# A change to a kernel

A Trainium2 kernel in raw Bass for eight cores. Each change is traced through the code before it is run; then its result is given, and at the end why.

## The inputs

From the reference program:

~~~python
kernel_name = 'mk_decoder_preln_d2_seqx_r2_6e9c13'
~~~

The reference program's inputs, by name, type and shape, before any split over the cores:

~~~text
x: float32 [8, 100, 512]
ctx_768: float32 [8, 722, 384]
L0_attn_time_decay: float32 [512]
L0_attn_time_first: float32 [512]
L0_attn_w_tk: float32 [512, 512]
L0_attn_w_tv: float32 [512, 512]
L0_attn_w_tr: float32 [512, 512]
L0_attn_w_ck: float32 [512, 2048]
L0_attn_w_cv: float32 [2048, 512]
L0_attn_w_cr: float32 [512, 512]
L0_attn_ln1_g: float32 [512]
L0_attn_ln1_b: float32 [512]
L0_attn_ln2_g: float32 [512]
L0_attn_ln2_b: float32 [512]
L0_attn_mix_k: float32 [1, 1, 512]
L0_attn_mix_v: float32 [1, 1, 512]
L0_attn_mix_r: float32 [1, 1, 512]
L0_attn_cmix_k: float32 [1, 1, 512]
L0_attn_cmix_r: float32 [1, 1, 512]
L0_xattn_Wq: float32 [512, 512]
L0_xattn_bq: float32 [512]
L0_xattn_Wk: float32 [384, 512]
L0_xattn_bk: float32 [512]
L0_xattn_Wv: float32 [384, 512]
L0_xattn_bv: float32 [512]
L0_xattn_Wo: float32 [512, 512]
L0_xattn_bo: float32 [512]
L0_ffn_centroids: float32 [8, 512]
L0_ffn_W1: float32 [8, 512, 2048]
L0_ffn_b1: float32 [8, 2048]
L0_ffn_W2: float32 [8, 2048, 512]
L0_ffn_b2: float32 [8, 512]
L1_attn_weight_q: float32 [512, 512]
L1_attn_weight_k: float32 [512, 512]
L1_attn_weight_v: float32 [512, 512]
L1_attn_theta: float32 [512]
L1_xattn_Wq: float32 [512, 1024]
L1_xattn_Wk: float32 [384, 1024]
L1_xattn_Wv: float32 [384, 1024]
L1_xattn_Wo: float32 [1024, 512]
L1_xattn_bo: float32 [512]
L1_ffn_qweights: int32 [6, 512, 512]
L1_ffn_scales: float32 [6, 512, 32]
L1_ffn_biases: float32 [6, 512]
L1_ffn_lora_a: float32 [6, 32, 512]
L1_ffn_lora_b: float32 [6, 512, 32]
L1_ffn_ln_gamma: float32 [3, 512]
L1_ffn_ln_beta: float32 [3, 512]
~~~

## The kernel

This version passes the check below. Parts that the changes do not touch are left out, as marked.

~~~python
from contextlib import ExitStack
import concourse.bass as bass
from concourse import mybir
from concourse.alu_op_type import AluOpType as ALU
F32, F32R, I32 = mybir.dt.float32, mybir.dt.float32r, mybir.dt.int32
ACT = mybir.ActivationFunctionType
AX = mybir.AxisListType
CORES = 8
P = 128
B, S, C = 8, 100, 512
KC = C // P
NKV, CKV = 722, 384
KX = CKV // P
KH = NKV // 2
KPARTS = (slice(0, KH + KH % 2), slice(KH + KH % 2, NKV))
# ... lines 16 to 22 left out
GROUP, RANK = 16, 32
EPS, NEG_INF, CLAMP = 1e-5, -1e38, 1e4
RING = 7
PAIRS = 3
# ... lines 27 to 43 left out
def stream():
    blocks = [("w", n) for n in ("w_tk", "w_tv", "w_tr")] + [("kv", "Wk")]
    mlp = [("w", ("L0", second, s)) for second, s in mlp_order(1)]
# ... lines 47 to 55 left out
STREAM = stream()
AT = {b: i for i, b in enumerate(STREAM)}
class Steps:
    def __init__(self, eng, sem):
        self.eng, self.sem, self.n = eng, sem, 0
    def __call__(self, ins):
        ins.then_inc(self.sem, 1)
        self.n += 1
    def settle(self):
        self.eng.wait_ge(self.sem, self.n)
class Core:
    def __init__(self, nc, ctx, d):
        self.nc, self.d, self.ctx = nc, d, ctx
        self.sems = {}
        self.ps = ctx.enter_context(nc.psum_tensor("ps", [P, 8, 512], F32))
        sb = lambda n, shape, dt=F32: ctx.enter_context(nc.sbuf_tensor(n, shape, dt))
        self.sb = sb
# ... lines 73 to 91 left out
        self.load = [self.sem(f"block_load{i}") for i in range(RING)]
# ... lines 93 to 98 left out
        self.free = {}
    def shared(self, *all_wanted):
        sets = []
        for wanted in all_wanted:
# ... lines 103 to 107 left out
    def sem(self, name):
        if name not in self.sems:
            self.sems[name] = self.ctx.enter_context(self.nc.semaphore(name))
        return self.sems[name]
    def col(self, name, i=0, n=1):
        return self.par[:, COL[name] + i:COL[name] + i + n]
    def slot(self, b):
        return self.ring[:, b % RING]
    def wait_block(self, eng, b):
        eng.wait_ge(self.load[b % RING], self.loads[b])
    def load_block(self, sp, b):
        if b >= RING:
            sp.wait_ge(*self.free[b - RING])
        kind, what = STREAM[b]
        sem, d = self.load[b % RING], self.d
        if kind == "w":
            sp.dma_start(self.slot(b), d["w"][d["w_at"][what]].rearrange("p (k n) -> p k n", n=C)).then_inc(sem, 16)
        elif kind == "kv":
            sp.dma_start(self.slot(b)[:, 0:KX], d["kv"][d["kv_at"][what]].rearrange("p (k n) -> p k n", n=C)).then_inc(sem, 16)
        elif kind == "q":
            sp.dma_start(self.slot(b).bitcast(I32), d["qw"][what].rearrange("p (k n) -> p k n", n=C)).then_inc(sem, 16)
        else:
            n = P // GROUP
            for k in range(KC):
                part = d["scales"][what, n * k:n * k + n, :].unsqueeze(1).to_broadcast([n, GROUP, C])
                sp.dma_start(self.slot(b)[:, k], part).then_inc(sem, 16)
def spread(cols, n=S):
    return cols.unsqueeze(2).to_broadcast([cols.shape[0], cols.shape[1], n])
def norm(m, dve, own, src, dst, eps=EPS):
# ... lines 137 to 141 left out
    dve.tensor_scalar(m.mv[:, 1:2], m.mv[:, 1:2], eps, None, ALU.add).then_inc(m.sem("norm_var"), 1)
# ... lines 143 to 147 left out
def keep_warm(m, pe, bank, n):
    for _ in range(n):
        pe.matmul(m.ps[:, bank, 0:P], m.ident[:, :], m.ident[:, :], start=True, stop=True)
def to_channels(m, pe, src, bank, chunks=KC):
# ... lines 152 to 154 left out
def turned(m, bank, chunks=KC):
    return m.ps[:, bank, 0:chunks * S].rearrange("p (k s) -> p k s", s=S)
def linear_channels(m, pe, b, src, bank):
    m.wait_block(pe, b)
    for c in range(KC):
        for k in range(KC):
            last = pe.matmul(m.ps[:, bank, c * S:(c + 1) * S], m.slot(b)[:, k, c * P:(c + 1) * P], src[:, k, :],
                             start=k == 0, stop=k == KC - 1)
    return last
def linear_tokens(m, pe, b, src, bank, start=True, stop=True):
    m.wait_block(pe, b)
# ... lines 166 to 190 stand in the diff
        pe.wait_ge(m.sem("tm_ry"), 1)
# ... lines 192 to 202 stand in the diff
        act.wait_ge(m.sem("wkv_diff"), 1)
        act.activation(self.t[:, :, :, :], self.t[:, :, :, :], ACT.Exp).then_inc(m.sem("wkv_exp"), 1)
        act.wait_ge(m.sem("tm_mm"), 2)
        act.activation(self.v[:, :, :], turned(m, 1), ACT.Copy).then_inc(m.sem("tm_v"), 1)
        beside(1)
        act.wait_ge(m.sem("wkv_diff"), 2)
        act.activation(self.qq[:, :, :], self.qq[:, :, :], ACT.Ln).then_inc(m.sem("wkv_exp"), 1)
        beside(2)
# ... lines 211 to 213 left out
        act.activation(self.r[:, :, :], turned(m, 2), ACT.Exp, scale=-1.0).then_inc(m.sem("tm_v"), 1)
# ... lines 215 to 217 left out
        beside(4)
    def vector(self, dve, own):
        m = self.m
        own(dve.memset(self.h[:, :, 0:1], 0.0))
        own(dve.memset(self.mx[:, :, 0:1], NEG_INF))
        own(dve.memset(self.qq[:, :, 0:1], 1.0))
        own(dve.memset(self.aa[:, :, 0:1], 0.0))
        dve.wait_ge(m.sem("x_load"), 16)
        own(norm(m, dve, own, m.x[:, :], m.u[:, :]))
# ... lines 227 to 248 stand in the diff
        own.settle()
        for c in range(KC):
            own(dve.tensor_tensor_scan(mx[:, c, 1:], k_[:, c, :], m.col("time_decay", c).to_broadcast([P, S]), NEG_INF,
                                       ALU.max, ALU.add))
        own.settle()
        own(dve.tensor_tensor(top[:, :, :], mx[:, :, 0:S], k_[:, :, :], ALU.max))
        own.settle()
        own(dve.tensor_tensor(t[:, 0], mx[:, :, 0:S], top[:, :, :], ALU.subtract))
        own(dve.tensor_tensor(t[:, 1], k_[:, :, :], top[:, :, :], ALU.subtract))
# ... lines 258 to 294 left out
        own.settle()
        own(dve.reciprocal(top[:, :, :], top[:, :, :]))
        own(dve.tensor_tensor(f[:, 0], f[:, 0], f[:, 1], ALU.add))
        own.settle()
        dve.wait_ge(m.sem("tm_mm"), 3)
        dve.tensor_tensor(self.a[:, 0], f[:, 0], top[:, :, :], ALU.mult).then_inc(m.sem("tm_ry"), 1)
        dve.wait_ge(m.sem("tm_back"), 1)
        own(dve.tensor_tensor(m.u[:, :], m.ps[0:S, 3, :], m.u[:, :], ALU.add))
# ... lines 303 to 324 stand in the diff
    def high(self, act, i, part=slice(0, KC)):
# ... lines 326 to 344 stand in the diff
                                 stop=stop and k == KC - 1 and b == 1)
        return last
    def tensor(self, pe, beside):
        m, n = self.m, self.n
        for s in range(-2, n + self.lag - 2):
            if s + 2 < n:
                t = s + 2
                if t >= 2:
                    pe.wait_ge(self.sem("evac"), t - 1)
                self.product(pe, self.A_BANK + t % 2, m.xp, self.index[0, t], True, True).then_inc(self.sem("a_mm"), 1)
            if 0 <= s + 1 < n:
                t = s + 1
                pe.wait_ge(self.sem("evac"), t + 1)
                if t >= 2:
                    pe.wait_ge(self.sem("hb"), t - 1)
                to_channels(m, pe, self.hs[:, t % 2], self.T_BANK + t % 2).then_inc(self.sem("turn"), 1)
            beside(s)
            b = s - self.lag + 2
            if b >= 0:
                e, j = divmod(b, NJ)
                pe.wait_ge(self.sem("h_low"), b + 1)
                if j == 0 and e >= 2:
# ... lines 367 to 411 stand in the diff
        done = PAIRS
        def bias(t):
            dve.wait_ge(self.sem("turn"), t + 1)
            if t >= 2:
# ... lines 416 to 442 stand in the diff
            if s != 1 and done < blocks:
                self.low(dve, done)
                done += 1
            if s != 0 and t < n:
                bias(t)
            if s >= 0 and done < blocks:
# ... lines 449 to 455 stand in the diff
        finish(self.experts - 1)
    def gpsimd(self, pool, own, beside):
        for t in range(self.n):
            if t in self.fast:
                continue
            pool.wait_ge(self.sem("hg"), t + 1)
            if t >= 2:
                pool.wait_ge(self.sem("b_mm"), t - 1)
            own(pool.tensor_copy(self.hp[:, t % 2, 0], self.hg[:, t % 2]))
            own.settle()
            pool.tensor_tensor(self.hp[:, t % 2, 1], self.hg[:, t % 2], self.hp[:, t % 2, 0].bitcast(F32),
                               ALU.subtract).then_inc(self.sem("h_low"), 1)
            beside(t)
def split_tokens_scalar(m, act, src, ready, name):
    act.wait_ge(*ready)
    act.activation(m.xp[:, 0], src, ACT.Copy).then_inc(m.sem(f"{name}_x_high"), 1)
# ... lines 472 to 483 stand in the diff
        m.free[self.cr] = (m.sem("cm_cr"), 1)
    def tensor(self, pe, ahead):
        m = self.m
        pe.wait_ge(m.sem("cm_norm"), 1)
        to_channels(m, pe, m.xn, 3).then_inc(m.sem("cm_turn"), 1)
        ahead(pe)
# ... lines 490 to 540 stand in the diff
            own(dve.reciprocal(self.gate, self.gate))
            own.settle()
        def finish(e):
            dve.wait_ge(m.sem("L0_b_mm"), NJ)
            own(dve.tensor_tensor(self.t[:, :], m.ps[0:S, WideMLP.Y_BANK, :], self.gate, ALU.mult))
            own.settle()
            own(dve.tensor_tensor(m.x[:, :], m.x[:, :], self.t[:, :], ALU.add))
            own.settle()
        self.mlp.vector(dve, finish, gate)
class KeysValues:
    def __init__(self, m, name, D, wk, wv, kt, vv, bias, banks, high=None):
        self.banks, self.highs = banks, high
        self.m, self.name, self.D, self.kt, self.vv, self.bias = m, name, D, kt, vv, bias
        self.w = wk + wv
        KG = 2 * KC
        self.groups = [("k", i, i, g) for i in range(len(wk)) for g in range(KG)]
        self.keys = len(self.groups)
        self.groups += [("v", i, len(wk) + i, r) for i in range(len(wv)) for r in range(KVC)]
        self.done = [max(g + 1 for g, group in enumerate(self.groups) if group[2] == b) for b in range(len(self.w))]
        for b, block in enumerate(self.w):
            m.free[block] = (m.sem(f"{name}_kv_mm"), self.done[b])
# ... lines 562 to 565 left out
    def high(self, act, b):
        m = self.m
        m.wait_block(act, self.w[b])
        if b >= 2:
            act.wait_ge(m.sem(f"{self.name}_kv_mm"), self.done[b - 2])
        act.activation(self.highs[:, b % 2], m.slot(self.w[b])[:, 0:KX], ACT.Copy).then_inc(m.sem(f"{self.name}_w_high"), 1)
    def low(self, dve, b):
        m = self.m
        dve.wait_ge(m.sem(f"{self.name}_w_high"), b + 1)
        dve.tensor_tensor(m.ring_low[:, self.w[b] % RING, 0:KX], m.slot(self.w[b])[:, 0:KX], self.highs[:, b % 2].bitcast(F32),
                          ALU.subtract).then_inc(m.sem(f"{self.name}_w_low"), 1)
    def tensor(self, pe, lo, hi):
# ... lines 578 to 582 left out
        for g in range(lo, hi):
            what, i, b, j = self.groups[g]
# ... lines 585 to 587 left out
            bank = self.banks[g % n]
# ... lines 589 to 598 left out
            for k in range(KX):
                for pw, pc in passes:
                    first, final = k == 0 and (pw, pc) == passes[0], k == KX - 1 and (pw, pc) == passes[-1]
                    if what == "k":
                        n, c = divmod(j, KC)
                        part = KPARTS[n]
# ... lines 605 to 610 left out
    def scalar(self, act, lo, hi):
        m = self.m
        for g in range(lo, hi):
            what, i, _, j = self.groups[g]
            act.wait_ge(m.sem(f"{self.name}_kv_mm"), g + 1)
            bank = self.banks[g % len(self.banks)]
            if what == "k":
                n, c = divmod(j, KC)
                part = KPARTS[n]
                to, of = self.kt[:, i * KC + c, part], m.ps[:, bank, 0:part.stop - part.start]
                if self.bias:
                    ins = act.activation(to, of, ACT.Identity, bias=m.col("bk", c))
                else:
                    ins = act.activation(to, of, ACT.Copy)
            else:
                if g == self.keys:
                    act.wait_ge(m.sem(f"{self.name}_pad"), 1)
                hs, n = C // self.D, self.rows(j)
                ins = act.activation(self.vv[0:n, j, i * hs:(i + 1) * hs, :],
                                     m.ps[0:n, bank, :].rearrange("p (h d) -> p h d", d=self.D), ACT.Copy)
            ins.then_inc(m.sem(f"{self.name}_kv"), 1)
    def vector_pad(self, dve):
        dve.memset(self.vv[:, KVC - 1], 0.0).then_inc(self.m.sem(f"{self.name}_pad"), 1)
class Attention:
    S_BANK, T_BANK, O_BANK = 0, 4, 6
    LAG_T, LAG_O = 3, 4
    def __init__(self, m, name, D, kv, clip, pick):
        self.m, self.name, self.D, self.kv, self.clip, self.pick = m, name, D, kv, clip, pick
        self.parts = H * D // C
    def sem(self, n):
        return self.m.sem(f"{self.name}_{n}")
# ... lines 642 to 648 left out
    def tensor(self, pe, fill):
# ... lines 650 to 660 left out
        def turn(h):
# ... lines 662 to 669 left out
            last.then_inc(self.sem("turn"), 1)
# ... lines 671 to 677 left out
        pe.wait_ge(self.sem("kv"), self.kv.keys)
        for i in range(H + self.LAG_O):
# ... lines 680 to 683 left out
            if i == self.LAG_T:
                pe.wait_ge(self.sem("kv"), len(self.kv.groups))
# ... lines 686 to 688 left out
            if i == H + self.LAG_O - 1:
# ... lines 690 to 693 left out
                pe.transpose(m.ps[0:H, self.T_BANK, 0:S], m.rec[:, :], m.ident[0:S, 0:S]).then_inc(self.sem("rec_turn"), 1)
# ... lines 695 to 703 left out
    def scalar(self, act, extra=None):
        m = self.m
        def evac(h):
            act.wait_ge(self.sem("turn"), h + 1)
            if h >= 2:
                act.wait_ge(self.sem("o_mm"), h - 1)
            act.activation(m.pt[:, h % 2].rearrange("p (n k) s -> p n (k s)", n=2),
                           m.ps[:, self.turn_bank(h):self.turn_bank(h) + 2, 0:3 * S], ACT.Copy).then_inc(self.sem("pt"), 1)
# ... lines 712 to 717 left out
                    act.wait_ge(self.sem("turn"), i - PROBS + 1)
# ... lines 719 to 729 left out
            act.activation(m.spread[:, i * KC:(i + 1) * KC], turned(m, self.S_BANK + i), ACT.Copy).then_inc(self.sem("spread"), 1)
    def vector(self, dve, own, extra=None):
# ... lines 732 to 748 left out
        def evac(h):
            dve.wait_ge(self.sem("turn"), h + 1)
            if h >= 2:
                dve.wait_ge(self.sem("o_mm"), h - 1)
            dve.tensor_copy(m.pt[:, h % 2].rearrange("p (n k) s -> p n (k s)", n=2),
                            m.ps[:, self.turn_bank(h):self.turn_bank(h) + 2, 0:3 * S]).then_inc(self.sem("pt"), 1)
# ... lines 755 to 769 left out
        for i in range(self.parts):
            dve.wait_ge(self.sem("spread"), i + 1)
            part = slice(i * KC, (i + 1) * KC)
            ins = dve.tensor_tensor(m.ot[:, part], turned(m, self.O_BANK + i), m.spread[:, part], ALU.mult)
            if self.clip:
                own(ins)
                own.settle()
                ins = dve.tensor_tensor(m.ot[:, part], m.ot[:, part], spread(m.col("bv", 0, KC)), ALU.add)
            ins.then_inc(self.sem("ot"), 1)
class CrossAttention:
    def __init__(self, m, name, D, wq, wo, kv, biases, pick):
        self.m, self.name, self.D, self.wq, self.wo, self.biases = m, name, D, wq, wo, biases
        self.core = Attention(m, name, D, kv, biases, pick)
        self.parts = len(wq)
        for i in range(self.parts):
            m.free[wq[i]] = (self.sem("q_mm"), i + 1)
            m.free[wo[i]] = (self.sem("out_mm"), i + 1)
    def sem(self, n):
        return self.m.sem(f"{self.name}_{n}")
# ... lines 789 to 795 left out
            pe.wait_ge(self.sem("kv"), self.core.kv.last_use(Attention.O_BANK + i))
# ... lines 797 to 802 left out
    def scalar(self, act, fill, extra):
        m = self.m
        act.wait_ge(self.sem("x_turn"), 1)
        act.activation(m.xt[:, :, :], turned(m, 3), ACT.Copy).then_inc(self.sem("xt"), 1)
        fill()
        self.core.scalar(act, extra)
    def vector(self, dve, own, extra=None):
# ... lines 810 to 827 left out
class Experts:
    def __init__(self, m, sb, mlp):
        self.m, self.mlp = m, mlp
        self.cen = sb("cen", [P, KC, E])
        self.b2 = sb("b2", [E, C])
        self.before = sb("before", [S, E, E])
        self.sc, self.rank = (sb(n, [S, E]) for n in ("gate_sc", "gate_rank"))
        self.cmp, self.eq = (sb(n, [S, E, E]) for n in ("gate_cmp", "gate_eq"))
        self.den = sb("gate_den", [S, 1])
        self.gt = sb("gate_t", [E, S])
# ... lines 838 to 841 left out
        sp.dma_start(self.before[:, :, :], m.d["before"]).then_inc(m.sem("gate_load"), 16)
# ... lines 843 to 861 left out
    def scalar(self, act):
        m = self.m
        split_tokens_scalar(m, act, turned(m, 3), (m.sem("moe_x_turn"), 1), "moe")
        act.activation(m.xt[:, :, :], turned(m, 3), ACT.Copy).then_inc(m.sem("moe_xt"), 1)
        act.wait_ge(m.sem("gate_mm"), 1)
        act.activation(self.sc[:, :], m.ps[0:S, 7, 0:E], ACT.Exp, scale=-1.0).then_inc(m.sem("gate_exp"), 1)
        act.wait_ge(m.sem("a_exp"), H)
        act.activation(m.nmax[:, 0], m.low_clamp[:, :], ACT.Gelu)
        self.mlp.scalar(act)
    def gpsimd(self, pool, own, beside):
        self.mlp.gpsimd(pool, own, beside)
    def gpsimd_ahead(self, pool):
        for i in range(PAIRS):
            self.mlp.low(pool, i)
    def vector(self, dve, own, at_end):
# ... lines 877 to 881 left out
        def step(ins):
# ... lines 883 to 907 left out
        def finish(e):
            if e == E - 1:
                at_end()
            dve.wait_ge(m.sem("moe_b_mm"), NJ * (e + 1))
            if e > 0:
                dve.wait_ge(m.sem("moe_y"), e)
            dve.scalar_tensor_tensor(m.x[:, :], m.ps[0:S, WideMLP.Y_BANK + e % 2, :], rank[:, e:e + 1], m.x[:, :],
                                     ALU.mult, ALU.add).then_inc(m.sem("moe_y"), 1)
        self.mlp.vector(dve, finish, biases)
        dve.wait_ge(m.sem("moe_y"), E)
class Retention:
    def __init__(self, m, sb, q, k):
        self.m, self.q, self.k = m, q, k
        self.theta = sb("theta", [P, KC])
        self.decay = sb("decay", [S, S])
        self.st = sb("ret_s", [S, S])
        self.blocks = [AT["w", n] for n in ("rq", "rk", "rv")]
        for i, b in enumerate(self.blocks):
            m.free[b] = (m.sem("ret_mm"), i + 1)
    def sync(self, sp):
        sp.dma_start(self.decay[:, :], self.m.d["decay"]).then_inc(self.m.sem("decay_load"), 16)
    def tensor(self, pe, between):
# ... lines 930 to 937 left out
        linear_tokens(m, pe, self.blocks[2], m.xt, 2).then_inc(m.sem("ret_mm"), 1)
# ... lines 939 to 948 left out
    def scalar(self, act, between):
        m = self.m
        act.activation(self.theta[:, :], m.col("theta", 0, KC), ACT.Exp, scale=0.0).then_inc(m.sem("ret_theta"), 1)
        between(0)
        act.wait_ge(m.sem("ret_turn"), 1)
        act.activation(m.xt[:, :, :], turned(m, 3), ACT.Copy).then_inc(m.sem("ret_xt"), 1)
        between(1)
        act.wait_ge(m.sem("ret_mm"), 3)
        act.activation(m.o[:, 0:C], m.ps[0:S, 2, :], ACT.Copy).then_inc(m.sem("ret_v"), 1)
    def vector(self, dve, own, after_norm):
# ... lines 959 to 962 left out
        for i, to in enumerate((self.q, self.k)):
            dve.wait_ge(m.sem("ret_mm"), i + 1)
            dve.tensor_tensor(to[:, :, :], turned(m, i), spread(self.theta[:, :]), ALU.mult).then_inc(m.sem("ret_qk"), 1)
        dve.wait_ge(m.sem("decay_load"), 16)
        dve.wait_ge(m.sem("ret_s_mm"), 1)
        dve.tensor_tensor(self.st[:, :], m.ps[0:S, 3, 0:S], self.decay[:, :], ALU.mult).then_inc(m.sem("ret_s"), 1)
# ... lines 969 to 971 left out
class Quantised:
    HALF = 7.5
    Y_BANK, Z_BANK, T_BANK, WARM_BANK = 0, 2, 3, 7
    def __init__(self, m, la, lb, z):
        self.m, self.la, self.lb, self.z = m, la, lb, z
        self.q = [AT["q", i] for i in range(LAYERS)]
        self.s = [AT["scale", i] for i in range(LAYERS)]
        for i in range(LAYERS):
            m.free[self.q[i]] = (m.sem("f_mm"), i + 1)
            m.free[self.s[i]] = (m.sem("f_weight"), i + 1)
    def sync(self, sp):
        m = self.m
        sp.wait_ge(m.sem("a_out_mm"), 1)
        sp.wait_ge(m.sem("moe_b_mm"), E * NJ)
        sp.dma_start(self.la[:, :, :, :], m.d["lora_a"]).then_inc(m.sem("lora_load"), 16)
        sp.dma_start(self.lb[:, :, :], m.d["lora_b"]).then_inc(m.sem("lora_load"), 16)
    def weight(self, dve, i, part=slice(0, KC)):
# ... lines 989 to 993 left out
        ins = dve.scalar_tensor_tensor(q, q.bitcast(I32), 7.5, m.slot(self.s[i])[:, part], ALU.subtract, ALU.mult)
        if part.stop == KC:
            ins.then_inc(m.sem("f_weight"), 1)
    def tensor(self, pe):
        m = self.m
        pe.wait_ge(m.sem("lora_load"), 32)
        for i in range(LAYERS):
            even, bank = i % 2 == 0, self.Y_BANK + i % 2
            if even:
# ... lines 1003 to 1005 left out
                to_channels(m, pe, m.xn if i == 0 else m.u, self.T_BANK).then_inc(m.sem("f_turn"), 1)
                keep_warm(m, pe, self.WARM_BANK, 3)
                pe.wait_ge(m.sem("f_xt"), i // 2 + 1)
            else:
                keep_warm(m, pe, self.WARM_BANK, 10)
                pe.wait_ge(m.sem("f_norm"), i // 2 + 1)
                to_channels(m, pe, m.xn, self.T_BANK).then_inc(m.sem("f_turn"), 1)
# ... lines 1013 to 1025 left out
            pe.matmul(m.ps[0:S, bank, :], self.z[:, :], self.lb[:, i, :], start=False, stop=True).then_inc(m.sem("f_mm"), 1)
    def scalar(self, act):
        m = self.m
        for i in range(LAYERS):
            act.wait_ge(m.sem("f_turn"), i + 1)
            if i % 2 == 0:
                act.activation(m.xt[:, :, :], turned(m, self.T_BANK), ACT.Copy).then_inc(m.sem("f_xt"), 1)
            else:
                for k in range(KC):
                    g = (i // 2) * KC + k
                    act.activation(m.xt[:, k, :], m.ps[:, self.T_BANK, k * S:(k + 1) * S], ACT.Gelu, scale=m.col("gamma", g),
                                   bias=m.col("beta", g)).then_inc(m.sem("f_gelu"), 1)
            act.wait_ge(m.sem("f_z_mm"), i + 1)
            act.activation(self.z[0:RANK, :], m.ps[0:RANK, self.Z_BANK, 0:S], ACT.Copy).then_inc(m.sem("f_z"), 1)
    def vector(self, dve, own):
# ... lines 1041 to 1044 left out
        dve.tensor_scalar(self.lb[:, :, :], self.lb[:, :, :], self.HALF, None, ALU.mult).then_inc(m.sem("f_lora"), 1)
# ... lines 1046 to 1048 left out
        for i in range(LAYERS):
            bank = m.ps[0:S, self.Y_BANK + i % 2, :]
# ... lines 1051 to 1053 left out
            if i % 2 == 0:
                norm(m, dve, own, bank, m.xn[:, :], EPS * self.HALF ** 2).then_inc(m.sem("f_norm"), 1)
# ... lines 1056 to 1058 left out
            elif i < LAYERS - 1:
                dve.scalar_tensor_tensor(m.u[:, :], bank, 1 / self.HALF, m.u[:, :], ALU.mult, ALU.add).then_inc(m.sem("f_h"), 1)
                dve.wait_ge(m.sem("f_h"), i // 2 + 2)
            else:
                dve.scalar_tensor_tensor(m.x[:, :], bank, 1 / self.HALF, m.x[:, :], ALU.mult, ALU.add).then_inc(m.sem("f_out"), 1)
def build(nc, d):
    with ExitStack() as ctx:
        m = Core(nc, ctx, d)
        sb = m.sb
        (pairs,), (kt1, vv1) = m.shared([("pairs", [P, PAIRS, 2, KC, C], F32R)],
                                      [("kt1", [P, 2 * KC, NKV], F32), ("vv1", [P, KVC, H, 64], F32)])
# ... lines 1070 to 1075 left out
        mixes, (m.ot, m.qh), (m.o, ret_q, ret_k) = m.shared(
            [(n, [P, 3, KC, S], F32) for n in ("tm_a", "tm_b")],
            [("ot", [P, 2 * KC, S], F32), ("qh", [P, H, S], F32)],
            [("o", [S, C], F32), ("ret_q", [P, KC, S], F32), ("ret_k", [P, KC, S], F32)])
        hidden, (kv_high, la) = m.shared([("hs", [S, 2, C], F32), ("hb", [P, 2, KC, S], F32), ("hg", [P, 2, KC, S], F32),
                                       ("hp", [P, 2, 2, KC, S], F32R)],
                                      [("kv_high", [P, 2, KX, C], F32R), ("la", [P, LAYERS, KC, RANK], F32)])
        m.spread = m.qh
# ... lines 1084 to 1090 stand in the diff
        ret = Retention(m, sb, ret_q, ret_k)
        kv1 = KeysValues(m, "b", 64, [AT["kv", f"xWk{i}"] for i in range(2)], [AT["kv", f"xWv{i}"] for i in range(2)], kt1, vv1, False, (6, 7, 4, 5), kv_high)
        x1 = CrossAttention(m, "b", 64, [AT["w", f"xWq{i}"] for i in range(2)], [AT["w", f"xWo{i}"] for i in range(2)], kv1, False, pick)
        ffn = Quantised(m, la, lb, z)
        HALVES = slice(0, KC // 2), slice(KC // 2, KC)
        N0, N1 = len(kv0.groups), len(kv1.groups)
        CUTS = (0, 3, 4, 6, 8, N1 - 4)
        def heads_load(sp, i):
            sp.dma_start(m.bo_row[:, :], d["bo"][i:i + 1].to_broadcast([S, C])).then_inc(m.sem(f"bo_load{i}"), 16)
            sp.dma_start(pick[:, 0:(i + 1) * KC], d[f"pick{i}"]).then_inc(m.sem(f"pick_load{i}"), 16)
        with nc.Block() as block:
            @block.sync
            def _(sp):
# ... lines 1104 to 1117 stand in the diff
                after = AT["kv", "xWv1"]
                for b in range(RING, len(STREAM)):
                    m.load_block(sp, b)
                    if b == after:
                        sp.wait_ge(m.sem("a_out_mm"), 1)
                        heads_load(sp, 1)
                        ffn.sync(sp)
                sp.wait_ge(m.sem("f_out"), 1)
                sp.dma_start(d["out"], m.x[:, :]).then_inc(m.sem("store"), 16)
# ... lines 1127 to 1136 stand in the diff
                keep_warm(m, pe, 7, 12)
                moe.tensor(pe)
                pe.wait_ge(m.sem("moe_y"), E - 1)
                ret.tensor(pe, lambda pe, i: kv1.tensor(pe, CUTS[i], CUTS[i + 1]))
                x1.tensor(pe, lambda i: kv1.tensor(pe, *((N1 - 4, N1 - 2), (N1 - 2, N1))[i]))
                keep_warm(m, pe, ffn.WARM_BANK, 12)
                ffn.tensor(pe)
# ... lines 1144 to 1159 stand in the diff
                    if 4 <= i < 4 + 4 * PAIRS and i % 4 < 2:
                        moe.mlp.high(act, i // 4 - 1, HALVES[i % 2])
                tm.scalar(act, beside_scans)
                cmix.scalar(act, lambda: kv0.scalar(act, 9, 11))
                kv0.scalar(act, 11, N0 - 1)
# ... lines 1165 to 1176 left out
                kv1.high(act, 3)
                kv1.scalar(act, kv1.done[1], N1 - 4)
                x1.scalar(act, lambda: kv1.scalar(act, N1 - 4, N1 - 2), lambda i: kv1.scalar(act, N1 - 2, N1) if i == 1 else None)
                ffn.scalar(act)
            @block.gpsimd
            def _(pool):
                own = Steps(pool, m.sem("pool_own"))
                pool.memset(m.power[:, :], -0.5).then_inc(m.sem("power"), 1)
# ... lines 1185 to 1194 stand in the diff
                moe.gpsimd_ahead(pool)
                inverse_deviation(m, pool, 5)
                def split_context(t):
                    k, low = divmod(t - 4, 2)
                    if not 0 <= k < KX:
                        return
                    if low:
                        own.settle()
# ... lines 1203 to 1233 left out
def kernel(**inputs):
# ... lines 1235 to 1242 left out
    L0, X0, F0, R1, X1, F1 = "L0_attn_", "L0_xattn_", "L0_ffn_", "L1_attn_", "L1_xattn_", "L1_ffn_"
# ... lines 1244 to 1250 left out
    for i in range(2):
        part = slice(i * C, (i + 1) * C)
        named |= {f"x{n}{i}": a[X1 + n][:, part] for n in ("Wq", "Wk", "Wv")} | {f"xWo{i}": a[X1 + "Wo"][part]}
    def block(what):
# ... lines 1255 to 1258 left out
        part = slice(j * C, (j + 1) * C)
        first, last = (a[L0 + "w_ck"], a[L0 + "w_cv"]) if name == "L0" else (a[F0 + "W1"][e], a[F0 + "W2"][e])
# ... lines 1261 to 1284 left out
    own = [{"x": np.ascontiguousarray(a["x"][c]),
            "ctx": np.ascontiguousarray(a["ctx_768"][c].reshape(NKV, KX, P).transpose(2, 1, 0))} for c in range(CORES)]
# ... lines 1287 to 1294 left out
~~~

## The check

Each version is built for the chip and then run in the instruction-level simulator with its race detector on. The run must end, and the outputs must be finite and agree with the reference within bounds. A version can fail by a data race, a semaphore race, a deadlock, NaN or inf, wrong values, a read of memory that it has not written, or a refusal by the build. The simulator fills memory that was never written with NaN and refuses most reads of bytes that still belong to an earlier tile. The race detector takes semaphore waits and drains, with what follows from them, as order. Queue order serves between TensorE's matmuls and transposes, except in the row-tile case below; on another engine it does not order a compute instruction's write after an earlier compute instruction's read, whatever the distance. It also counts as data races, when nothing orders them, two engines on one PSUM bank and 32-partition quadrant, reads included; two matmuls from different row tiles of one tiling mode into one bank and quadrant; and two Pool instructions in which different Q7 cores both read or both write the same 16 partitions, the cores being counted from each operand's start partition. A wait on an engine's compute instruction covers its earlier compute instructions. Most reads of SBUF or PSUM bytes last written under another tensor's name are refused, padding included.

## Change 1, to the kernel above

~~~diff
--- before.py
+++ after.py
@@ -166,25 +166,31 @@
     for k in range(KC):
         last = pe.matmul(m.ps[0:S, bank, :], src[:, k, :], m.slot(b)[:, k, :], start=start and k == 0, stop=stop and k == KC - 1)
     return last
+def mix_tokens(m, dve, own, h, step, wanted, done):
+    own.settle()
+    own(dve.tensor_tensor(step, h[:, :, 1:], h[:, :, 0:S], ALU.subtract))
+    own.settle()
+    for to, mix in wanted:
+        for k in range(KC):
+            dve.scalar_tensor_tensor(to[:, k], step[:, k], m.col(mix, k), h[:, k, 0:S], ALU.mult, ALU.add).then_inc(m.sem(done), 1)
 class TimeMix:
     def __init__(self, m, sb, mixes, state):
         self.m = m
         self.h = sb("tm_h", [P, KC, S + 1])
-        self.keep = sb("tm_keep", [P, 3, KC])
         self.a, self.b = mixes
         self.k, self.v, self.r, self.mx, self.qq, self.aa, self.t, self.f, self.top = state
         self.blocks = [AT["w", n] for n in ("w_tk", "w_tv", "w_tr")]
         for i, b in enumerate(self.blocks):
             m.free[b] = (m.sem("tm_mm"), i + 1)
-    def tensor(self, pe, beside):
+    def tensor(self, pe):
         m = self.m
         pe.wait_ge(m.sem("const_load"), 16)
         keep_warm(m, pe, 7, 8)
         pe.wait_ge(m.sem("tm_norm"), 1)
         to_channels(m, pe, m.xn, 3).then_inc(m.sem("tm_turn"), 1)
-        beside()
+        keep_warm(m, pe, 7, 12)
         for i, b in enumerate(self.blocks):
-            pe.wait_ge(m.sem("tm_mixed"), i + 1)
+            pe.wait_ge(m.sem("tm_mixed"), KC * (i + 1))
             linear_channels(m, pe, b, self.a[:, i], i).then_inc(m.sem("tm_mm"), 1)
     def tensor_back(self, pe):
         m = self.m
@@ -192,11 +198,6 @@
         for k in range(KC):
             last = pe.transpose(m.ps[0:S, 3, k * P:(k + 1) * P], self.a[:, 0, k, :], m.ident[:, :])
         last.then_inc(m.sem("tm_back"), 1)
-    def gpsimd(self, pool):
-        m = self.m
-        pool.wait_ge(m.sem("tm_h"), 1)
-        for i in range(3):
-            pool.tensor_tensor(self.b[:, i], self.h[:, :, 0:S], spread(self.keep[:, i]), ALU.mult).then_inc(m.sem("tm_old"), 1)
     def scalar(self, act, beside):
         m = self.m
         beside(0)
@@ -227,22 +228,12 @@
         own.settle()
         norm(m, dve, own, m.u[:, :], m.xn[:, :]).then_inc(m.sem("tm_norm"), 1)
         dve.wait_ge(m.sem("param_load"), 16)
-        own(dve.tensor_scalar(self.keep[:, :, :], m.col("mix_k", 0, 3 * KC).rearrange("p (i k) -> p i k", k=KC), -1.0, 1.0,
-                              ALU.mult, ALU.add))
         dve.wait_ge(m.sem("tm_turn"), 1)
         for k in range(KC):
-            ins = dve.tensor_scalar(self.h[:, k, 1:], m.ps[:, 3, k * S:(k + 1) * S], m.col("ln1_g", k), m.col("ln1_b", k),
-                                    ALU.mult, ALU.add)
-            if k < KC - 1:
-                own(ins)
-        own.settle()
-        ins.then_inc(m.sem("tm_h"), 1)
-        dve.wait_ge(m.sem("tm_h"), 1)
-        for i, n in enumerate(("mix_k", "mix_v", "mix_r")):
-            own(dve.tensor_tensor(self.a[:, i], self.h[:, :, 1:], spread(m.col(n, 0, KC)), ALU.mult))
-            own.settle()
-            dve.wait_ge(m.sem("tm_old"), i + 1)
-            dve.tensor_tensor(self.a[:, i], self.a[:, i], self.b[:, i], ALU.add).then_inc(m.sem("tm_mixed"), 1)
+            own(dve.tensor_scalar(self.h[:, k, 1:], m.ps[:, 3, k * S:(k + 1) * S], m.col("ln1_g", k), m.col("ln1_b", k),
+                                  ALU.mult, ALU.add))
+        mix_tokens(m, dve, own, self.h, self.b[:, 0], [(self.a[:, i], n) for i, n in enumerate(("mix_k", "mix_v", "mix_r"))],
+                   "tm_mixed")
         k_, t, f, mx, qq, aa, top = self.k, self.t, self.f, self.mx, self.qq, self.aa, self.top
         dve.wait_ge(m.sem("tm_mm"), 1)
         own(dve.tensor_copy(k_[:, :, :], turned(m, 0)))
@@ -303,22 +294,27 @@
         own.settle()
 class WideMLP:
     A_BANK, T_BANK, Y_BANK = 0, 2, 4
-    def __init__(self, m, name, experts, pairs, bufs, relu):
-        self.m, self.name, self.experts, self.pairs, self.relu = m, name, experts, pairs, relu
+    def __init__(self, m, name, experts, pairs, bufs, relu, plain=None):
+        self.m, self.name, self.experts, self.pairs, self.relu, self.plain = m, name, experts, pairs, relu, plain
         self.n = experts * NJ
+        self.whole = 2 if relu else 0
         self.fast = list(range(self.n)) if relu else [0, self.n - 2, self.n - 1]
         self.lag = 2 if relu else 3
-        self.early, self.late = ((-1, 1), (0,)) if relu else ((), ())
         self.order = mlp_order(experts)
         self.index = {o: i for i, o in enumerate(self.order)}
         self.raw = [AT["w", (name, second, s)] for second, s in self.order]
         self.hs, self.hb, self.hg, self.hp = bufs
         for i, b in enumerate(self.raw):
-            m.free[b] = (self.sem(f"w_low{i % PAIRS}"), i // PAIRS + 1)
+            m.free[b] = (self.sem("a_mm"), i + 1) if i < self.whole else self.split(i)
     def sem(self, n):
         return self.m.sem(f"{self.name}_{n}")
     def hidden(self, t):
         return (self.hb if self.relu else self.hg)[:, t % 2]
+    def split(self, i, what="low"):
+        n, at = divmod(i - self.whole, PAIRS)
+        return self.sem(f"w_{what}{at}"), n + 1
+    def pair(self, i):
+        return self.pairs[:, (i - self.whole) % PAIRS]
     def used(self, i):
         second, s = self.order[i]
         return (self.sem("b_mm") if second else self.sem("a_mm")), s + 1
@@ -326,19 +322,23 @@
         m = self.m
         if part.start == 0:
             m.wait_block(act, self.raw[i])
-            if i >= PAIRS:
+            if i >= PAIRS + self.whole:
                 act.wait_ge(*self.used(i - PAIRS))
-        ins = act.activation(self.pairs[:, i % PAIRS, 0, part], m.slot(self.raw[i])[:, part], ACT.Copy)
+        ins = act.activation(self.pair(i)[:, 0, part], m.slot(self.raw[i])[:, part], ACT.Copy)
         if part.stop == KC:
-            ins.then_inc(self.sem(f"w_high{i % PAIRS}"), 1)
+            ins.then_inc(self.split(i, "high")[0], 1)
     def low(self, eng, i):
         m = self.m
-        eng.wait_ge(self.sem(f"w_high{i % PAIRS}"), i // PAIRS + 1)
-        eng.tensor_tensor(self.pairs[:, i % PAIRS, 1], m.slot(self.raw[i]), self.pairs[:, i % PAIRS, 0].bitcast(F32),
-                          ALU.subtract).then_inc(self.sem(f"w_low{i % PAIRS}"), 1)
+        eng.wait_ge(*self.split(i, "high"))
+        eng.tensor_tensor(self.pair(i)[:, 1], m.slot(self.raw[i]), self.pair(i)[:, 0].bitcast(F32),
+                          ALU.subtract).then_inc(self.split(i)[0], 1)
     def product(self, pe, bank, src, i, start, stop):
-        pe.wait_ge(self.sem(f"w_low{i % PAIRS}"), i // PAIRS + 1)
-        w = self.pairs[:, i % PAIRS]
+        if i < self.whole:
+            return linear_tokens(self.m, pe, self.raw[i], self.plain, bank, start, stop)
+        if i == self.whole:
+            pe.wait_ge(self.m.sem(f"{self.name}_x_low"), 1)
+        pe.wait_ge(*self.split(i))
+        w = self.pair(i)
         for k in range(KC):
             for a, b in ((0, 0), (1, 0), (0, 1)):
                 last = pe.matmul(self.m.ps[0:S, bank, :], src[:, a, k, :], w[:, b, k, :], start=start and k == 0 and a == b,
@@ -367,45 +367,49 @@
                     pe.wait_ge(self.sem("y"), e - 1)
                 self.product(pe, self.Y_BANK + e % 2, self.hp[:, b % 2], self.index[1, b], j == 0, j == NJ - 1
                              ).then_inc(self.sem("b_mm"), 1)
-    def scalar(self, act, between=None):
-        m, n = self.m, self.n
+    def evac(self, act, t):
+        m = self.m
+        act.wait_ge(self.sem("a_mm"), t + 1)
+        if t >= 2:
+            act.wait_ge(self.sem("turn"), t - 1)
+        act.activation(self.hs[:, t % 2], m.ps[0:S, self.A_BANK + t % 2, :], ACT.Relu if self.relu else ACT.Copy
+                       ).then_inc(self.sem("evac"), 1)
+    def activate(self, act, t):
+        m = self.m
+        if t >= 2:
+            act.wait_ge(self.sem("h_low"), t - 1)
+        if self.relu:
+            act.wait_ge(self.sem("turn"), t + 1)
+            act.activation(self.hb[:, t % 2], turned(m, self.T_BANK + t % 2), ACT.Square).then_inc(self.sem("hb"), 1)
+        else:
+            act.wait_ge(self.sem("hb"), t + 1)
+            act.activation(self.hg[:, t % 2], self.hb[:, t % 2], ACT.Gelu).then_inc(self.sem("hg"), 1)
+        if t in self.fast:
+            if t >= 2:
+                act.wait_ge(self.sem("b_mm"), t - 1)
+            act.wait_ge(self.sem("hb" if self.relu else "hg"), t + 1)
+            act.activation(self.hp[:, t % 2, 0], self.hidden(t), ACT.Copy).then_inc(self.sem("h_high"), 1)
+    def split_vector(self, dve, t):
+        dve.wait_ge(self.sem("h_high"), self.fast.index(t) + 1)
+        if t > 0:
+            dve.wait_ge(self.sem("h_low"), t)
+        dve.tensor_tensor(self.hp[:, t % 2, 1], self.hidden(t), self.hp[:, t % 2, 0].bitcast(F32),
+                          ALU.subtract).then_inc(self.sem("h_low"), 1)
+    def scalar(self, act):
+        n = self.n
         blocks = len(self.order)
         done = PAIRS
-        def evac(t):
-            act.wait_ge(self.sem("a_mm"), t + 1)
-            if t >= 2:
-                act.wait_ge(self.sem("turn"), t - 1)
-            act.activation(self.hs[:, t % 2], m.ps[0:S, self.A_BANK + t % 2, :], ACT.Relu if self.relu else ACT.Copy).then_inc(self.sem("evac"), 1)
-        def activate(t):
-            if t >= 2:
-                act.wait_ge(self.sem("h_low"), t - 1)
-            if self.relu:
-                act.wait_ge(self.sem("turn"), t + 1)
-                act.activation(self.hb[:, t % 2], turned(m, self.T_BANK + t % 2), ACT.Square).then_inc(self.sem("hb"), 1)
-            else:
-                act.wait_ge(self.sem("hb"), t + 1)
-                act.activation(self.hg[:, t % 2], self.hb[:, t % 2], ACT.Gelu).then_inc(self.sem("hg"), 1)
-            if t in self.fast:
-                if t >= 2:
-                    act.wait_ge(self.sem("b_mm"), t - 1)
-                act.wait_ge(self.sem("hb" if self.relu else "hg"), t + 1)
-                act.activation(self.hp[:, t % 2, 0], self.hidden(t), ACT.Copy).then_inc(self.sem("h_high"), 1)
         for s in range(-2, n):
-            if s >= -1 and s not in self.late and (self.relu or s != 1) and done < blocks:
+            if s >= -1 and s != 1 and done < blocks:
                 self.high(act, done)
                 done += 1
             if s + 2 < n:
-                evac(s + 2)
-            if s >= 0 and s not in self.early and done < blocks:
+                self.evac(act, s + 2)
+            if s >= 0 and done < blocks:
                 self.high(act, done)
                 done += 1
             if 0 <= s + 1 < n:
-                activate(s + 1)
-            if s in self.early and done < blocks:
-                self.high(act, done)
-                done += 1
-            if s == -1 and between:
-                between()
+                self.activate(act, s + 1)
     def vector(self, dve, finish, beside):
         m, n = self.m, self.n
         blocks = len(self.order)
@@ -416,27 +420,7 @@
                 dve.wait_ge(self.sem("hg"), t - 1)
             dve.tensor_tensor(self.hb[:, t % 2], turned(m, self.T_BANK + t % 2), spread(m.col("b1", t * KC, KC)),
                               ALU.add).then_inc(self.sem("hb"), 1)
-        def split(t):
-            dve.wait_ge(self.sem("h_high"), self.fast.index(t) + 1)
-            if t > 0:
-                dve.wait_ge(self.sem("h_low"), t)
-            dve.tensor_tensor(self.hp[:, t % 2, 1], self.hidden(t), self.hp[:, t % 2, 0].bitcast(F32),
-                              ALU.subtract).then_inc(self.sem("h_low"), 1)
-        for s in range(-2, n if self.relu else -2):
-            t = s + 1
-            if s >= -1 and s not in self.late and done < blocks:
-                self.low(dve, done)
-                done += 1
-            if s in self.late and done < blocks:
-                self.low(dve, done)
-                done += 1
-            if t in self.fast:
-                split(t)
-            if (s >= 0 and s not in self.late or s in self.early) and done < blocks:
-                self.low(dve, done)
-                done += 1
-            beside(s)
-        for s in range(-1, -1 if self.relu else n):
+        for s in range(-1, n):
             t = s + 1
             if s == 0:
                 bias(t)
@@ -449,7 +433,7 @@
                 self.low(dve, done)
                 done += 1
             if t in self.fast:
-                split(t)
+                self.split_vector(dve, t)
             beside(s)
             if s > NJ and s % NJ == 1:
                 finish(s // NJ - 1)
@@ -472,12 +456,39 @@
 def split_tokens_vector(m, dve, src, name):
     dve.wait_ge(m.sem(f"{name}_x_high"), 1)
     dve.tensor_tensor(m.xp[:, 1], src, m.xp[:, 0].bitcast(F32), ALU.subtract).then_inc(m.sem(f"{name}_x_low"), 1)
+class NarrowMLP(WideMLP):
+    def scalar(self, act, gate):
+        self.evac(act, 0)
+        self.high(act, 4)
+        self.evac(act, 1)
+        self.activate(act, 0)
+        gate()
+        self.evac(act, 2)
+        self.high(act, 5)
+        self.activate(act, 1)
+        self.high(act, 6)
+        self.evac(act, 3)
+        self.activate(act, 2)
+        self.high(act, 7)
+        self.activate(act, 3)
+    def vector(self, dve, finish, gate):
+        self.low(dve, 2)
+        self.low(dve, 3)
+        self.low(dve, 4)
+        self.split_vector(dve, 0)
+        gate()
+        self.low(dve, 5)
+        self.split_vector(dve, 1)
+        self.low(dve, 6)
+        self.split_vector(dve, 2)
+        self.low(dve, 7)
+        self.split_vector(dve, 3)
+        finish(0)
 class ChannelMix:
     GATE_BANK = 5
     def __init__(self, m, sb, tm, mlp):
         self.m, self.mlp = m, mlp
         self.h, self.a, self.b = tm.h, tm.a, tm.b
-        self.keep = sb("cm_keep", [P, 2, KC])
         self.gate = m.o[:, 0:C]
         self.t = m.xn
         self.cr = AT["w", "w_cr"]
@@ -490,51 +501,31 @@
         def gate(s):
             if s != -1:
                 return
-            pe.wait_ge(m.sem("cm_mixed"), 2)
+            pe.wait_ge(m.sem("cm_mixed"), 2 * KC)
             linear_tokens(m, pe, self.cr, self.a[:, 2], self.GATE_BANK).then_inc(m.sem("cm_cr"), 1)
-        pe.wait_ge(m.sem("L0_x_low"), 1)
+        pe.wait_ge(m.sem("cm_mixed"), KC)
         self.mlp.tensor(pe, gate)
-    def gpsimd_ahead(self, pool):
-        for i in range(PAIRS - 1):
-            self.mlp.low(pool, i)
-    def gpsimd(self, pool):
-        m = self.m
-        pool.wait_ge(m.sem("cm_h"), 1)
-        for i in range(2):
-            pool.tensor_tensor(self.b[:, 1 + i], self.h[:, :, 0:S], spread(self.keep[:, i]), ALU.mult).then_inc(m.sem("cm_old"), 1)
-        self.mlp.low(pool, PAIRS - 1)
     def scalar(self, act, ahead):
         m = self.m
-        split_tokens_scalar(m, act, self.a[:, 1], (m.sem("cm_mixed"), 1), "L0")
+        split_tokens_scalar(m, act, self.a[:, 1], (m.sem("cm_mixed"), KC), "L0")
         ahead()
         def gate():
             act.wait_ge(m.sem("cm_cr"), 1)
+            act.wait_ge(m.sem("L0_x_low"), 1)
             act.activation(self.gate, m.ps[0:S, self.GATE_BANK, :], ACT.Exp, scale=-1.0).then_inc(m.sem("cm_exp"), 1)
         self.mlp.scalar(act, gate)
     def vector(self, dve, own):
         m = self.m
         norm(m, dve, own, m.u[:, :], m.xn[:, :]).then_inc(m.sem("cm_norm"), 1)
-        own(dve.tensor_scalar(self.keep[:, :, :], m.col("cmix_k", 0, 2 * KC).rearrange("p (i k) -> p i k", k=KC), -1.0, 1.0,
-                              ALU.mult, ALU.add))
         own(dve.tensor_tensor(m.x[:, :], m.x[:, :], m.u[:, :], ALU.add))
         dve.wait_ge(m.sem("cm_turn"), 1)
         for k in range(KC):
-            ins = dve.tensor_scalar(self.h[:, k, 1:], m.ps[:, 3, k * S:(k + 1) * S], m.col("ln2_g", k), m.col("ln2_b", k),
-                                    ALU.mult, ALU.add)
-            if k < KC - 1:
-                own(ins)
-        own.settle()
-        ins.then_inc(m.sem("cm_h"), 1)
-        dve.wait_ge(m.sem("cm_h"), 1)
-        for i, n in enumerate(("cmix_k", "cmix_r")):
-            own(dve.tensor_tensor(self.a[:, 1 + i], self.h[:, :, 1:], spread(m.col(n, 0, KC)), ALU.mult))
-            own.settle()
-            dve.wait_ge(m.sem("cm_old"), i + 1)
-            dve.tensor_tensor(self.a[:, 1 + i], self.a[:, 1 + i], self.b[:, 1 + i], ALU.add).then_inc(m.sem("cm_mixed"), 1)
+            own(dve.tensor_scalar(self.h[:, k, 1:], m.ps[:, 3, k * S:(k + 1) * S], m.col("ln2_g", k), m.col("ln2_b", k),
+                                  ALU.mult, ALU.add))
+        mix_tokens(m, dve, own, self.h, self.b[:, 0], [(self.a[:, 1 + i], n) for i, n in enumerate(("cmix_k", "cmix_r"))],
+                   "cm_mixed")
         split_tokens_vector(m, dve, self.a[:, 1], "L0")
-        def gate(s):
-            if s != -1:
-                return
+        def gate():
             dve.wait_ge(m.sem("cm_exp"), 1)
             own(dve.tensor_scalar(self.gate, self.gate, 1.0, None, ALU.add))
             own.settle()
@@ -1084,7 +1075,7 @@
         pick = sb("pick", [H, 2 * KC, P])
         z = sb("z", [RANK + 1, S])
         tm = TimeMix(m, sb, mixes, state)
-        cmix = ChannelMix(m, sb, tm, WideMLP(m, "L0", 1, pairs, hidden, True))
+        cmix = ChannelMix(m, sb, tm, NarrowMLP(m, "L0", 1, pairs, hidden, True, mixes[0][:, 1]))
         kv0 = KeysValues(m, "a", 32, [AT["kv", "Wk"]], [AT["kv", "Wv"]], kt0, vv0, True, (6, 5, 7))
         x0 = CrossAttention(m, "a", 32, [AT["w", "Wq"]], [AT["w", "Wo"]], kv0, True, pick)
         moe = Experts(m, sb, WideMLP(m, "moe", E, pairs, hidden, False))
@@ -1104,14 +1095,14 @@
                 sp.dma_start(m.x[:, :], d["x"]).then_inc(m.sem("x_load"), 16)
                 sp.dma_start(m.ident[:, :], d["ident"]).then_inc(m.sem("const_load"), 16)
                 sp.dma_start(m.par[:, :], d["params"]).then_inc(m.sem("param_load"), 16)
+                m.load_block(sp, AT["w", "w_tk"])
+                m.load_block(sp, AT["w", "w_tv"])
                 sp.dma_start(m.ctx_t[:, :, KPARTS[0]], d["ctx"][:, :, KPARTS[0]]).then_inc(m.sem("ctx_load0"), 16)
-                first = AT["kv", "Wk"]
-                m.load_block(sp, first)
-                m.load_block(sp, AT["w", "w_tk"])
+                m.load_block(sp, AT["kv", "Wk"])
+                m.load_block(sp, AT["w", "w_tr"])
                 sp.dma_start(m.ctx_t[:, :, KPARTS[1]], d["ctx"][:, :, KPARTS[1]]).then_inc(m.sem("ctx_load1"), 16)
-                for b in range(RING):
-                    if b not in (first, AT["w", "w_tk"]):
-                        m.load_block(sp, b)
+                for b in range(AT["kv", "Wk"] + 1, RING):
+                    m.load_block(sp, b)
                 heads_load(sp, 0)
                 moe.sync(sp)
                 ret.sync(sp)
@@ -1127,10 +1118,10 @@
                 sp.wait_ge(m.sem("store"), 16)
             @block.tensor
             def _(pe):
-                tm.tensor(pe, lambda: kv0.tensor(pe, 0, 2))
-                kv0.tensor(pe, 2, 8)
+                tm.tensor(pe)
+                kv0.tensor(pe, 0, 7)
                 tm.tensor_back(pe)
-                kv0.tensor(pe, 8, 9)
+                kv0.tensor(pe, 7, 9)
                 cmix.tensor(pe, lambda pe: kv0.tensor(pe, 9, 11))
                 kv0.tensor(pe, 11, N0 - 1)
                 x0.tensor(pe, lambda i: kv0.tensor(pe, *((N0 - 1, N0 - 1), (N0 - 1, N0))[i]))
@@ -1144,16 +1135,14 @@
             @block.scalar
             def _(act):
                 def beside_scans(i):
-                    if i == 0:
-                        kv0.scalar(act, 0, 2)
-                    if i == 2:
-                        cmix.mlp.high(act, 0)
+                    if i == 3:
+                        kv0.scalar(act, 0, 1)
                     if i == 4:
-                        kv0.scalar(act, 2, 4)
-                        cmix.mlp.high(act, 1)
-                        kv0.scalar(act, 4, 8)
+                        kv0.scalar(act, 1, 3)
                         cmix.mlp.high(act, 2)
-                        kv0.scalar(act, 8, 9)
+                        kv0.scalar(act, 3, 5)
+                        cmix.mlp.high(act, 3)
+                        kv0.scalar(act, 5, 9)
                 def beside_heads(i):
                     if i == 1:
                         kv0.scalar(act, N0 - 1, N0)
@@ -1185,10 +1174,7 @@
                 pool.wait_ge(m.sem("power"), 1)
                 inverse_deviation(m, pool, 1)
                 inverse_deviation(m, pool, 2)
-                tm.gpsimd(pool)
-                cmix.gpsimd_ahead(pool)
                 inverse_deviation(m, pool, 3)
-                cmix.gpsimd(pool)
                 pool.wait_ge(m.sem("tm_back"), 1)
                 pool.memset(m.pr[:, :, NKV:], 0.0).then_inc(m.sem("probs_pad"), 1)
                 inverse_deviation(m, pool, 4)
~~~

### Trace

1. Hunks in order.
- `mix_tokens` is new. It uses `b[:, 0]` as the difference and signals once per chunk.
- TimeMix: `keep`, the Pool method, `tm_h` and `tm_old` go; `tm_mixed` waits become `KC * (i + 1)`; `keep_warm(m, pe, 7, 12)` replaces two kv groups.
- WideMLP: `plain`, `whole`, `split`, `pair`, a new `m.free`, and the raw fp32 path in `product`. Its closures `evac`, `activate` and `split` become methods (`split` as `split_vector`).
- NarrowMLP: unrolled ScalarE and VectorE schedules.
- ChannelMix: per-chunk `cm_mixed`, an `L0_x_low` wait in `gate`, and no Pool work.
- build: `mixes[0][:, 1]` as `plain`; new load order; kv0 cuts 0-7, 7-9, 9-11 on PE and 0-1, 1-3, 3-5, 5-9 on ScalarE; Pool calls dropped.

2. `mix_tokens` values. `step = h[1:] - h[0:S]`, then `step*mix + h[0:S]`, which is mix·h + (1-mix)·h_prev, the old formula. Shapes: `to[:, k]`, `step[:, k]` and `h[:, k, 0:S]` are [128,100] and the scalar is [128,1]. The argument order matches the file's other `scalar_tensor_tensor` calls. Column 0 of h is memset in `own`, and the first `own.settle()` covers it and the h writes. The second covers `step`. All operands are SBUF fp32 at partition 0.

3. Counts. TimeMix issues 12 increments; PE waits 4, 8, 12. ChannelMix issues 8; PE waits 4 (`a[:, 1]`) and 8 (`a[:, 2]`), ScalarE waits 4. All come from one engine, whose queue the Trainium skill's PSUM page calls strict FIFO, so value 4 has one meaning.

4. The new multiply-adds are not counted in `own`. Can ChannelMix overwrite h, `b[:, 0]` or `a` while TimeMix instructions still read them? VectorE has passed `dve.wait_ge(m.sem("tm_mm"), 3)`. That increment follows PE's wait for `tm_mixed` 12, hence all twelve reads of h and step, and PE's own reads of `a[:, 0..2]`. `a[:, 0]`, rewritten for `tm_ry`, sits behind the same wait. Closed.

5. `plain` is `tm_a[:, 1]`. Which bytes can change under it? `m.o` is overlaid on the same set: if both start at offset 0, o is 2048 bytes per partition, and `a[:, 1]` is bytes 1600 to 3200. Gate's Exp into `m.o[:, 0:C]` would then overwrite 1600..2048 of it. Readers: PE in products 0 and 1, ScalarE in x_high, VectorE in x_low. PE order is s=-2: a0; s=-1: a1, turn 0, then `beside(-1)` issuing `cm_cr`. Matmuls complete in program order, so `act.wait_ge(m.sem("cm_cr"), 1)` covers both products. The added `act.wait_ge(m.sem("L0_x_low"), 1)` covers VectorE's read, and x_low itself waited for x_high. `cm_cr` reads `a[:, 2]`, bytes 3200..4800, outside o. Closed without needing the exact layout.

6. `xp` reads. The wait moved from the start of the phase to `if i == self.whole`. For L0 the first product using xp is a2, at s=0. `mlp_order` is left out, but free entries `a_mm` i+1 for i<2 require indices 0 and 1 to be a0 and a1. PE issues a2 before b0, and the weights follow that order, making index 2 a2. For moe, whole is 0, so product 0 waits `moe_x_low`; `split_tokens_vector` would raise it in left-out lines, paired with the visible moe x_high.

7. Pair slots. L0 indices 2..7 go to slots 0,1,2,0,1,2, with semaphore values 1,1,1,2,2,2. `high(4)` needs no wait (slot 2 fresh). `high(5)` waits use of 2, `high(6)` of 3, `high(7)` of 4: same slots. `low` follows `high`, so the second half is also free. Moe's first highs take slots last read by L0 5..7. x0's input depends on `finish`, which waits `L0_b_mm` NJ, so they come later.

8. Ring release. Raw 0 and 1 are read only by PE now, so `a_mm` 1 and 2 are right. For the rest, `low` follows ScalarE's read. Can the later release of raw 0 stall a load needed earlier? Raw 0 is at block 4 or beyond, so it gates block 11 or beyond. Before a0, PE needs Wv for group 8 and ScalarE needs raw 3. The stream's middle lines are left out; with only Wv and w_cr inserted, raw 3 is at most at block 9, gated by `tm_mm`. Wv's place is unseen, but preceding cmix use suggests an early one. A residual risk.

9. L0 progress, with order a0,a1,a2,b0,a3,b1,b2,b3.
- ScalarE: evac0, high4, evac1, activate0, gate, evac2 (a_mm 3), high5 (a_mm 3), activate1, high6 (b_mm 1), evac3 (a_mm 4), activate2 (h_low 1, b_mm 1), high7 (a_mm 4), activate3.
- VectorE: low2, low3, low4, split0, gate, low5, split1, low6, split2, low7, split3.
- a2 needs low2 and evac 1. b0 needs h_low 1 from split0 and low3, both before gate completes. So high6 is reached. a3 needs low4 and evac 2. b1 needs split1 and low5, whose high5 precedes. Turn 3 needs evac 4; b2 and b3 need low6 and low7. If instead index 3 is a3 and 4 is b0, high6 waits a_mm 4 and high7 waits b_mm 1; a3 then needs low3 and evac 2. No cycle either way.

10. Buffers. `evac` at t>=2 waits turn t-1. hp's low half at t=2 follows `h_high`, given after b_mm 1. hb at t=2 waits h_low 1. `split_vector` index equals t for relu.

11. PSUM. Bank 5: group 10 of kv0 sits there (10 mod 3 = 1), and gate's matmul rewrites it. PE's wait for `L0_evac` 1 precedes gate, and ScalarE evacuates groups 9 and 10 in `ahead()` before evac0. Bank 3: turn 1 follows `cm_mixed`, after VectorE's h reads. Banks 0 to 2 had readers that precede `tm_ry`. The 12 warm matmuls use bank 7 before any kv group. Closed.

12. kv0 schedule. PE groups 0..6 over three banks need evacuation through group 3. ScalarE evacuates 0 at beside(3), 1-2, high2, 3-4, high3, 5-8. Group 7 needs evacuation of 4, already done before high3. `tm_ry` depends on ScalarE work before beside(4), the last call. No cycle. Group 8 needs evacuation of 5, after high3, which needs only a load.

13. Pool. Removed `tm_old`, `cm_old`, `tm_h`, `cm_h` have no remaining waiters. The pr memset still follows `tm_back`. L0's lows are all in VectorE's list: 2..7 once each. Load order: 0, 1, Wk=3, w_tr=2, then 4..6, each block once.

14. Nothing found fails. The riskiest access is PE's fp32 read of `a[:, 1]` beside the overlaid gate, closed by `cm_cr` following both products and the added x_low wait. The unseen stream order leaves a small deadlock risk. The forecast is a pass.

Verdict before the run: it passes the check (chance of passing: 85 in 100).

### Result

The version passed the check. It also gave the right result on a Trainium2 chip.

## Why change 1 passed

A near version failed with a data race:

~~~text
RaceCondition: Single-core race (core 0)
WRITE(o) without proper synchronization with prior op READ(tm_a) which is DVE instruction #87, but this WRITE is only synchronized with DVE instructions through #86.
Prior Instruction I-4070 : DVE TensorTensor wait:S[L0_x_high]>=1 out=[dt.float32r@xp_set+400:[[800, 128], [1, 400]]] in=[dt.float32@tm_a_set+400:[[1200, 128], [1, 400]], dt.float32@xp_set:[[800, 128], [1, 400]]] op=AluOpType.subtract  update:S[L0_x_low]++1
Current Instruction I-3046 : ACT Activation wait:S[cm_cr]>=1 out=[dt.float32@o_set:[[512, 100], [1, 512]]] in=[dt.float32@ps_set+2560:[[4096, 100], [1, 512]], 0, -1, 0] func=ActivationFunctionType.Exp  update:S[cm_exp]++1
~~~

From that version to this one:

~~~diff
--- before.py
+++ after.py
@@ -458,5 +458,4 @@
     dve.tensor_tensor(m.xp[:, 1], src, m.xp[:, 0].bitcast(F32), ALU.subtract).then_inc(m.sem(f"{name}_x_low"), 1)
 class NarrowMLP(WideMLP):
-    AHEAD = (2, 3)
     def scalar(self, act, gate):
         self.evac(act, 0)
@@ -513,4 +512,5 @@
         def gate():
             act.wait_ge(m.sem("cm_cr"), 1)
+            act.wait_ge(m.sem("L0_x_low"), 1)
             act.activation(self.gate, m.ps[0:S, self.GATE_BANK, :], ACT.Exp, scale=-1.0).then_inc(m.sem("cm_exp"), 1)
         self.mlp.scalar(act, gate)
~~~

The change makes PE read the raw fp32 mix result `mixes[0][:, 1]` and stops products 0 and 1 from waiting for `L0_x_low`. That wait used to stand before the MLP, so `cm_cr` also implied that VectorE had finished its subtract from `a[:, 1]`. Now `cm_cr` implies only PE's work and the waits that PE has passed, such as `cm_mixed` and `L0_evac` 1, and none of these follows the subtract.

The danger is the gate: `m.o[:, 0:C]` shares a set with `tm_a`. The message shows the write at the start of `o_set` and the read at element 400 of `tm_a_set`. o covers elements 0 to 511 and VectorE reads `tm_a` elements 400 to 799, so 400 to 511 overlap if the two sets share a base, as the reported race implies.

The near version's gate waited only `cm_cr`, and the detector found DVE #87, the subtract that raises `L0_x_low`, unordered with the Exp, whose DVE knowledge reached #86. The added `act.wait_ge(m.sem("L0_x_low"), 1)` closes that pair. The other readers are covered: PE's two products precede the `cm_cr` matmuls in program order, and the subtract itself waited for ScalarE's `L0_x_high`. The rule is the check's: semaphore waits give order across engines. The removed `AHEAD` has no printed use.

The trace in hindsight. The forecast was right. Step 5 decided it: it computed the overlap 1600..2048, listed PE, ScalarE and VectorE as readers, and closed VectorE's read by the added wait, exactly the pair in the near version's message. Step 6 rested on left-out lines for the `mlp_order` inference and for `moe_x_low`, and step 8 left the position of Wv in the stream open; the pass settles, in the simulator and in the chip run, that no deadlock follows from it.

To carry over. When a wait is moved later or off one engine's path, list every buffer reuse that relied on it indirectly, including overlaid tensors under other names, and check that each reader still reaches the overwriting engine by a wait.
